# A change to a kernel

A Trainium2 kernel in Tile for eight cores. Each change is traced through the code before it is run; then its result is given, and at the end why.

## The inputs

From the reference program:

~~~python
kernel_name = 'mk_decoder_postln_d1_seqx_r4_aee5e3'
~~~

The reference program's inputs, by name, type and shape, before any split over the cores:

~~~text
x: bfloat16 [8, 256, 256]
ctx_1024: bfloat16 [8, 256, 256]
L0_attn_A_log: bfloat16 [256, 16]
L0_attn_W_B: bfloat16 [16, 256]
L0_attn_W_C: bfloat16 [256, 16]
L0_attn_D_skip: bfloat16 [256]
L0_attn_log_dt: bfloat16 [256]
L0_attn_W_in: bfloat16 [512, 256]
L0_attn_b_in: bfloat16 [512]
L0_attn_W_out: bfloat16 [256, 256]
L0_attn_b_out: bfloat16 [256]
L0_attn_ln_g: bfloat16 [256]
L0_attn_ln_b: bfloat16 [256]
L0_xattn_igate_w: bfloat16 [8, 768]
L0_xattn_igate_b: bfloat16 [8]
L0_xattn_fgate_w: bfloat16 [8, 768]
L0_xattn_fgate_b: bfloat16 [8]
L0_xattn_norm_w: bfloat16 [256]
L0_ffn_gate_w: bfloat16 [6, 256]
L0_ffn_gate_b: bfloat16 [6]
L0_ffn_ew1: bfloat16 [6, 256, 256]
L0_ffn_ew2: bfloat16 [6, 256, 256]
L0_ffn_ew3: bfloat16 [6, 256, 256]
L0_ffn_fc1: bfloat16 [256, 256]
L0_ffn_fc2: bfloat16 [256, 256]
L0_ffn_fc3: bfloat16 [256, 256]
~~~

## The kernel

This version passes the check below. Lines that stand in the diff are not repeated here, as marked.

~~~python
import math
import numpy as np
import concourse.bass as bass
import concourse.tile as tile
from concourse import mybir
BF = mybir.dt.bfloat16
FH = mybir.dt.float16
F32 = mybir.dt.float32
ALU = mybir.AluOpType
AF = mybir.ActivationFunctionType
X = mybir.AxisListType.X
def input_shard_spec():
    b = (("core_a", "core_b", "hbm"), None, None)
    return {"x": b, "ctx_1024": b}
def _consts():
    import ml_dtypes
    p = np.arange(128)
    bf = ml_dtypes.bfloat16
    h16 = np.float16
    cat = lambda *a: np.concatenate([np.ascontiguousarray(x).view(np.uint16) for x in a], 1).view(bf)
    idn = (p[:, None] == p[None, :]).astype(np.float32)
    flip = ((p[:, None] // 32 == p[None, :] // 32) & (p[:, None] % 32 + p[None, :] % 32 == 31)).astype(h16)
    tau = np.concatenate([-8.0 * np.arange(32), -1.0 * np.arange(8)])[None, :].repeat(128, 0)
    dm = np.zeros((128, 4, 16))
    for g in range(4):
        dm[p, g, 4 * g + p // 32] = 1.0
    caus = (np.arange(32)[None, :] + p[:, None] % 32 >= 31).astype(h16)
    one = cat(idn.astype(bf), flip, tau.astype(bf), dm.reshape(128, 64).astype(bf), caus)
    up = (np.arange(256)[None, :] >= p[:, None]).astype(h16)
# ... lines 30 to 36 stand in the diff
    V, S, P, T = nc.vector, nc.scalar, nc.gpsimd, nc.tensor
    I = {k.replace("L0_", ""): v for k, v in ins.items()}
    out = outs[0]
    scratch = nc.dram_tensor("toep_scratch", [32 + 16 * 256], FH)
    c1, c2, c3 = _consts()
# ... lines 42 to 48 stand in the diff
            return pp.tile(shape, dt, name=name, tag="ps")
# ... lines 50 to 56 stand in the diff
            (recv,) = cc.sems
            cc.remote_dma_broadcast_einops(every[:], mine, remote_sem=recv, repeat="R p f -> S p R f")
            cc.wait_inc(recv, 16, acquire=[every[:]])
        nc.sync.dma_start(
# ... lines 61 to 67 stand in the diff
        t = cp.tile(shape, dt, name=name)
        q.dma_start(out=t[:], in_=src)
        return t
    tokv = lambda a: a[0, :, :].rearrange("(c p) d -> p c d", p=128)
    mat = lambda a: a[:, :].rearrange("(c p) d -> p c d", p=128)
    S.preload_act_table_set("natural_log_exp_and_others")
    alog = load(Q, "alog", [128, 2, 16], I["attn_A_log"][:, :].rearrange("(c p) s -> p c s", p=128))
# ... lines 75 to 105 stand in the diff
    dmask = cst[:, 296:360].rearrange("p (g s) -> p g s", g=4)
    caus = cst[:, 360:392].bitcast(FH)
    idh = cst2[:, 0:128].bitcast(FH)
    idn = cst2[:, 128:256].bitcast(FH)
    upw = cst2[:, 256:512].bitcast(FH)
    neg = cst2[:, 512:640]
    two = cst2[:, 640:768]
    hmask = cst2[:, 768:772]
    def cpy(e, o, i):
        if e is S:
            S.copy(out=o, in_=i)
        else:
            e.tensor_copy(out=o, in_=i)
    def tr_mat(e, src, o, pool=None):
        pt = (pool or ps2)([128, 2, 256], BF, "tr_ps")
        for dc in range(2):
            for oc in range(2):
                T.transpose(pt[:, dc, oc * 128 : oc * 128 + 128], src[:, oc, dc * 128 : dc * 128 + 128], idb)
        cpy(e, o, pt[:])
    order = [6, 0, 1, 2, 3, 4, 5]
    wT = {e: cp.tile([128, 3, 2, 256], BF, name=f"wT{e}") for e in order}
    todo = [(e, k) for e in order for k in range(3)]
    def fill(*engs, pool=None):
        for e in engs:
            if todo:
                i, k = todo.pop(0)
# ... lines 132 to 138 stand in the diff
    def ln_rs(mv, name):
        rs = sb([128, 2], F32, name + "_rs")
        S.activation(out=rs[:], in_=mv[:, :, 1], func=AF.Ln, bias=eps5[:])
        S.activation(out=rs[:], in_=rs[:], func=AF.Exp, scale=-0.5)
        return rs
    def ln_stat(mv, c, src, name):
        st = sb([128, 6], F32, f"{name}{c}_st")
        V.bn_stats(out=st[:], in_=src)
        return lambda: V.bn_aggr(out=mv[:, c, :], in_=st[:])
    def ln_stats(mv, srcs, name):
        for f in [ln_stat(mv, c, s, name) for c, s in enumerate(srcs)]:
            f()
    def ln_apply(o, src, mv, rs, c):
        V.tensor_scalar(out=o, in0=src, scalar1=mv[:, c, 0:1], scalar2=rs[:, c : c + 1], op0=ALU.subtract, op1=ALU.mult)
    eps5 = cp.tile([128, 1], F32, name="eps5")
    V.memset(eps5[:], 1e-5)
    ones16 = cp.tile([128, 16], F32, name="ones16")
    V.memset(ones16[:], 1.0 / 256)
    big = cp.tile([8, 256], BF, name="big")
    V.memset(big[:], 3e38)
    lg8 = cp.tile([128, 2, 8], F32, name="lg8")
# ... lines 160 to 172 stand in the diff
    earg = sb([128, 2, 16, 40], F32, "earg")
    pta = sb([128, 2, 16, 32], FH, "pta")
    ptb = sb([128, 2, 16, 8], FH, "ptb")
    V.tensor_scalar(out=lac[:, :, 16], in0=ldt[:], scalar1=math.log(1e-4), scalar2=0.0, op0=ALU.max, op1=ALU.min)
    V.scalar_tensor_tensor(out=lac[:, :, 0:16], in0=alog[:], scalar=30.0, in1=lac[:, :, 16:17].to_broadcast([128, 2, 16]), op0=ALU.min, op1=ALU.add)
    S.activation(out=ela[:], in_=lac[:], func=AF.Exp)
    V.tensor_scalar(out=ela[:, :, 0:16], in0=ela[:, :, 0:16], scalar1=-math.log(1e-8), scalar2=1e-8, op0=ALU.min, op1=ALU.max)
    for c in range(2):
        (V, P)[c].tensor_tensor(
            out=earg[:, c],
            in0=ela[:, c, 0:16].unsqueeze(2).to_broadcast([128, 16, 40]),
            in1=tau.unsqueeze(1).to_broadcast([128, 16, 40]),
            op=ALU.mult,
        )
    ln_stats(mv0, [x_sb[:, 0, :], x_sb[:, 1, :]], "ln0")
    S.activation(out=pta[:, 0], in_=earg[:, 0, :, 0:32], func=AF.Exp)
# ... lines 189 to 194 stand in the diff
            T.matmul(aps_[:, g], pta[:, c, 4 * g : 4 * g + 4, :], ptb[:, c, 4 * g : 4 * g + 4, :], start=c == 0 and g == 0, stop=c == 1, skip_group_check=True)
    a_sb = sb([128, 4, 8], FH, "a_sb")
    for s in range(4):
# ... lines 198 to 225 stand in the diff
            T.transpose(xps[:, dc, c * 128 : c * 128 + 128], xh[:, c, dc * 128 : dc * 128 + 128], flp)
    xnT = sb([128, 2, 256], FH, "xnT")
    for dc in range(2):
        V.tensor_scalar(out=xnT[:, dc, :], in0=xps[:, dc, :], scalar1=vc[:, dc, LG : LG + 1], scalar2=vc[:, dc, LB : LB + 1], op0=ALU.mult, op1=ALU.add)
    xpT = sb([128, 2, 256], FH, "xpT")
    zT = sb([128, 2, 256], FH, "zT")
    xpr = sb([128, 2, 8, 4, 32], FH, "xpr")
    def proj(m):
        q = ps([128, 2, 256], F32, f"xz{m}")
        for ec in range(2):
            for dc in range(2):
# ... lines 237 to 247 stand in the diff
    cps = ps([128, 2, 256], BF, "cps")
# ... lines 249 to 257 stand in the diff
            T.matmul(bps[:, j, :], xpr[:, dc, j], wbT[:, dc, :], start=dc == 0, stop=dc == 1)
    bm = sb([128, 8, 4, 16], FH, "bm")
    for k in range(2):
        js = slice(4 * k, 4 * k + 4)
# ... lines 262 to 278 stand in the diff
    dtm = sb([16, 1], F32, "dtm")
    V.tensor_copy(out=dtm[:], in_=dps[:])
    wps2 = ps([16, 256], BF, "wps2")
    for c in range(2):
        T.transpose(wps2[:, c * 128 : c * 128 + 128], wc[:, c, :], idb)
    wcT = sb([16, 256], BF, "wcT")
    V.tensor_copy(out=wcT[:], in_=wps2[:])
    woutT = cp.tile([128, 2, 256], BF, name="woutT")
    tr_mat(V, wout, woutT[:], ps)
    gps = ps([128, 6, 16], BF, "gps")
    for k in range(6):
# ... lines 290 to 312 stand in the diff
            out=kTm[:, dc],
            in0=ctxT[:, dc, :].unsqueeze(1).to_broadcast([128, 4, 256]),
# ... lines 315 to 320 stand in the diff
    for c in range(2):
        P.tensor_tensor(
            out=vaug[:, c, :, 0:32],
            in0=ctx[:, c, :].rearrange("p (h e) -> p h e", h=8),
# ... lines 325 to 374 stand in the diff
        for c in range(2):
            T.matmul(hp[:, c, :], yz[:, dc, c * 128 : c * 128 + 128], woutT[:, dc, :], start=False, stop=dc == 1, skip_group_check=True)
# ... lines 377 to 386 stand in the diff
    gu = sb([128, 2, 16], F32, "gu")
    for c in range(2):
        V.scalar_tensor_tensor(out=gu[:, c, :], in0=sw_g[:], scalar=nb1[:, c : c + 1], in1=cg[:, c, :], op0=ALU.mult, op1=ALU.add)
    for c in range(2):
        V.scalar_tensor_tensor(out=ga[:, c, :], in0=hg[:, c, :], scalar=rs1[:, c : c + 1], in1=gu[:, c, :], op0=ALU.mult, op1=ALU.add)
# ... lines 392 to 628 stand in the diff
~~~

## The check

Each version is built for the chip and then run in the instruction-level simulator with its race detector on. The run must end, and the outputs must be finite and agree with the reference within bounds. A version can fail by a data race, a semaphore race, a deadlock, NaN or inf, wrong values, a read of memory that it has not written, or a refusal by the build. The simulator fills memory that was never written with NaN and refuses most reads of bytes that still belong to an earlier tile. Tile gives a tile its slot at its first write; tiles of one tag take their slots in the order in which the code first writes them, while other ready work may be reordered; a deadlock over slots is found when the kernel is built.

## Change 1, to the kernel above

~~~diff
--- before.py
+++ after.py
@@ -30,7 +30,11 @@
     neg = np.where(p[None, :] >= p[:, None], 0.0, -30000.0).astype(bf)
     hm = (p[:, None] // 32 == np.arange(4)[None, :]).astype(bf)
     two = cat(idn.astype(h16), -idn.astype(h16), up, neg, (2 * idn).astype(bf), hm)
-    s8 = np.repeat(np.eye(8), 128, axis=1).astype(bf)
+    s8 = np.zeros((40, 2048))
+    s8[0:8, 0:1024] = np.repeat(np.eye(8), 128, axis=1)
+    s8[0:8, 1024:2048] = -s8[0:8, 0:1024]
+    s8[32:40, 1024:2048] = -s8[0:8, 0:1024]
+    s8 = s8.astype(bf)
     return one, two, s8
 def kernel(tc, ins, outs):
     nc = tc.nc
@@ -42,7 +46,7 @@
     c1d, c2d, c3d = (nc.inline_tensor(c, f"kconst{i}") for i, c in enumerate((c1, c2, c3)))
     with tc.sbuf_pool(name="cst", bufs=1) as cp, tc.sbuf_pool(name="wrk", bufs=1) as wp, tc.sbuf_pool(
         name="rot", bufs=3
-    ) as rp, tc.psum_pool(name="ps", bufs=6) as pp, tc.psum_pool(name="pf", bufs=2) as pf:
+    ) as rp, tc.psum_pool(name="ps", bufs=5) as pp, tc.psum_pool(name="pf", bufs=2) as pf, tc.psum_pool(name="pj", bufs=1) as pj:
         def sb(shape, dt, name):
             return wp.tile(shape, dt, name=name)
         def ps(shape, dt, name):
@@ -50,7 +54,7 @@
         def ps2(shape, dt, name):
             return pf.tile(shape, dt, name=name, tag="pf")
         with tc.manual_schedule():
-            o_sb = body(nc, tc, I, scratch, (c1d, c2d, c3d), cp, sb, rp, ps, ps2)
+            o_sb = body(nc, tc, I, scratch, (c1d, c2d, c3d), cp, sb, rp, ps, ps2, pj)
         every = cp.tile([128, 8, 512], BF, name="every")
         mine = o_sb[:].rearrange("p c d -> p (c d)")
         with tc.collective(replica_groups=[list(range(8))], shared_outs=[every[:]], sems=1) as cc:
@@ -61,7 +65,7 @@
             out=out[:, :, :].rearrange("r (c p) d -> p r c d", p=128),
             in_=every[:].rearrange("p r (c d) -> p r c d", c=2),
         )
-def body(nc, tc, I, scratch, cdram, cp, sb, rp, ps, ps2):
+def body(nc, tc, I, scratch, cdram, cp, sb, rp, ps, ps2, pj):
     V, S, P, T = nc.vector, nc.scalar, nc.gpsimd, nc.tensor
     Q, A = nc.sync, nc.scalar
     def load(q, name, shape, src, dt=BF):
@@ -75,31 +79,24 @@
     ldt = load(Q, "ldt", [128, 2], I["attn_log_dt"][:].rearrange("(c p) -> p c", p=128))
     x_sb = load(Q, "x_sb", [128, 2, 256], tokv(I["x"]))
     cst = load(Q, "cst", [128, 392], cdram[0][:, :])
-    vec = cp.tile([6, 256], BF, name="vec")
+    vec = cp.tile([5, 256], BF, name="vec")
     for i, n in enumerate(["attn_ln_g", "attn_ln_b", "attn_D_skip"]):
         P.dma_start(out=vec[i : i + 1, :], in_=I[n][:].unsqueeze(0))
     P.dma_start(out=vec[3:5, :], in_=I["attn_b_in"][:].rearrange("(r d) -> r d", r=2))
-    P.dma_start(out=vec[5:6, :], in_=I["attn_b_out"][:].unsqueeze(0))
     win = load(Q, "win", [128, 4, 256], mat(I["attn_W_in"]))
     wb = load(Q, "wb", [16, 256], I["attn_W_B"][:, :])
-    ctx = load(Q, "ctx", [128, 2, 256], tokv(I["ctx_1024"]))
     cst2 = load(Q, "cst2", [128, 772], cdram[1][:, :])
-    wout = load(Q, "wout", [128, 2, 256], mat(I["attn_W_out"]))
-    wc = load(Q, "wc", [128, 2, 16], I["attn_W_C"][:, :].rearrange("(c p) s -> p c s", p=128))
-    gw = cp.tile([16, 768], BF, name="gw")
-    Q.dma_start(out=gw[0:8, :], in_=I["xattn_igate_w"][:, :])
-    Q.dma_start(out=gw[8:16, :], in_=I["xattn_fgate_w"][:, :])
     zpad = cp.tile([1, 32], FH, name="zpad")
     V.memset(zpad[:], 0.0)
     Q.dma_start(out=scratch[0:32].unsqueeze(0), in_=zpad[:])
+    ctx = load(Q, "ctx", [128, 2, 256], tokv(I["ctx_1024"]))
+    wc = load(Q, "wc", [128, 2, 16], I["attn_W_C"][:, :].rearrange("(c p) s -> p c s", p=128))
+    wout = load(Q, "wout", [128, 2, 256], mat(I["attn_W_out"]))
     ew = [[None] * 3 for _ in range(7)]
-    for k in range(3):
-        ew[6][k] = load(Q, f"fc{k}", [128, 2, 256], mat(I[f"ffn_fc{k + 1}"]))
-    def load_ew(e):
-        for k in range(3):
-            ew[e][k] = load(Q, f"ew{k}_{e}", [128, 2, 256], I[f"ffn_ew{(1, 3, 2)[k]}"][e, :, :].rearrange("(c p) d -> p c d", p=128))
-    load_ew(0)
-    load_ew(1)
+    def load_ew(e, ks=(0, 1, 2)):
+        for k in ks:
+            src = mat(I[f"ffn_fc{k + 1}"]) if e == 6 else I[f"ffn_ew{(1, 3, 2)[k]}"][e, :, :].rearrange("(c p) d -> p c d", p=128)
+            ew[e][k] = load(Q, f"ew{k}_{e}", [128, 2, 256], src)
     idb = cst[:, 0:128]
     flp = cst[:, 128:256].bitcast(FH)
     tau = cst[:, 256:296]
@@ -132,7 +129,7 @@
                 tr_mat(e, ew[i][k], wT[i][:, k], pool)
     jk = cp.tile([128, 512], BF, name="jk")
     V.memset(jk[:], 0.0)
-    jp = ps2([128, 512], F32, "jp")
+    jp = pj.tile([128, 512], F32, name="jp")
     def warm(n):
         for _ in range(n):
             T.matmul(jp[:], jk[:, 0:128], jk[:], start=True, stop=True)
@@ -160,13 +157,15 @@
     V.memset(lg8[:], -1e30)
     lnb = sb([128, 1], F32, "lnb")
     V.memset(lnb[:], 0.5 * math.log(32.0))
+    ngs = cp.tile([40, 256], BF, name="ngs")
+    V.memset(ngs[:], 0.0)
     avg = cp.tile([128, 128], BF, name="avg")
     V.memset(avg[:], 1.0 / 128)
-    vaug = sb([128, 2, 8, 33], FH, "vaug")
-    V.memset(vaug[:], 1.0)
+    vaug = sb([128, 2, 8, 65], FH, "vaug")
+    V.memset(vaug[:, :, :, 32], 1.0)
     onesb = cp.tile([128, 128], BF, name="onesb")
     V.memset(onesb[:], 1.0)
-    warm(4)
+    warm(9)
     mv0 = sb([128, 2, 2], F32, "ln0_mv")
     lac = sb([128, 2, 17], F32, "lac")
     ela = sb([128, 2, 17], F32, "ela")
@@ -189,6 +188,13 @@
     S.activation(out=ptb[:, 0], in_=earg[:, 0, :, 32:40], func=AF.Exp)
     S.activation(out=pta[:, 1], in_=earg[:, 1, :, 0:32], func=AF.Exp)
     S.activation(out=ptb[:, 1], in_=earg[:, 1, :, 32:40], func=AF.Exp)
+    winT = cp.tile([128, 2, 2, 256], BF, name="winT")
+    tr_mat(V, win[:, 0:2, :], winT[:, 0], ps)
+    wps = ps([128, 2, 16], BF, "wps")
+    for c in range(2):
+        T.transpose(wps[:, c, :], wb[:, c * 128 : c * 128 + 128], idb[0:16, 0:16])
+    wbT = sb([128, 2, 16], BF, "wbT")
+    V.tensor_copy(out=wbT[:], in_=wps[:])
     aps_ = ps([128, 4, 4, 8], F32, "aps")
     for c in range(2):
         for g in range(4):
@@ -198,28 +204,26 @@
         r = slice(32 * s, 32 * s + 32)
         V.tensor_scalar(out=a_sb[r], in0=aps_[r, :, s, :], scalar1=1.0 / 256, scalar2=None, op0=ALU.mult)
     Q.dma_start(out=bass.AP(scratch, 32, [[8, 128], [1024, 4], [1, 8]]), in_=a_sb[:])
+    gw = cp.tile([16, 768], BF, name="gw")
+    Q.dma_start(out=gw[0:8, :], in_=I["xattn_igate_w"][:, :])
+    Q.dma_start(out=gw[8:16, :], in_=I["xattn_fgate_w"][:, :])
+    load_ew(6)
     toep = cp.tile([128, 4, 256], FH, name="toep")
     for s in range(4):
         Q.dma_start(out=toep[32 * s : 32 * s + 32], in_=bass.AP(scratch, 256 * s + 1, [[1, 32], [1024, 4], [1, 256]]))
-    for e in range(2, 6):
+    for e in range(6):
         load_ew(e)
+    vps = ps([128, 2, 6], BF, "vps")
+    for c in range(2):
+        T.transpose(vps[:, c, 0:5], vec[:, c * 128 : c * 128 + 128], idb[0:5, 0:5])
+    vc = sb([128, 2, 5], F32, "vcols")
+    V.tensor_copy(out=vc[:], in_=vps[:, :, 0:5])
+    LG, LB, DSK, BI0, BI1 = range(5)
     rs0 = ln_rs(mv0, "ln0")
     xh = sb([128, 2, 256], FH, "xh")
     for c in range(2):
         ln_apply(xh[:, c, :], x_sb[:, c, :], mv0, rs0, c)
-    vps = ps([128, 2, 6], BF, "vps")
-    for c in range(2):
-        T.transpose(vps[:, c, :], vec[:, c * 128 : c * 128 + 128], idb[0:6, 0:6])
-    vc = sb([128, 2, 6], F32, "vcols")
-    V.tensor_copy(out=vc[:], in_=vps[:])
-    LG, LB, DSK, BI0, BI1, BO = range(6)
-    winT = cp.tile([128, 2, 2, 256], BF, name="winT")
-    tr_mat(V, win[:, 0:2, :], winT[:, 0], ps)
-    wps = ps([128, 2, 16], BF, "wps")
-    for c in range(2):
-        T.transpose(wps[:, c, :], wb[:, c * 128 : c * 128 + 128], idb[0:16, 0:16])
-    wbT = sb([128, 2, 16], BF, "wbT")
-    V.tensor_copy(out=wbT[:], in_=wps[:])
+    vec2 = cp.tile([128, 2], BF, name="vec2")
     xps = ps([128, 2, 256], FH, "xps")
     for c in range(2):
         for dc in range(2):
@@ -237,11 +241,11 @@
                 T.matmul(q[:, ec, :], winT[:, m, dc, ec * 128 : ec * 128 + 128], xnT[:, dc, :], start=dc == 0, stop=dc == 1)
         return q
     q = proj(0)
-    tr_mat(S, win[:, 2:4, :], winT[:, 1], ps)
     b = vc[:, :, BI0 : BI0 + 1]
     V.tensor_scalar(out=xpT[:, 0, :], in0=q[:, 0, :], scalar1=b[:, 0], scalar2=None, op0=ALU.add)
     S.activation(out=xpT[:, 1, :], in_=q[:, 1, :], func=AF.Identity, bias=b[:, 1])
     S.preload_act_table_set("silu_and_others")
+    tr_mat(S, win[:, 2:4, :], winT[:, 1], ps)
     for dc in range(2):
         V.tensor_copy(out=xpr[:, dc], in_=xpT[:, dc, :].rearrange("p (j t) -> p j t", j=8).unsqueeze(2).to_broadcast([128, 8, 4, 32]))
     ctxT = sb([128, 2, 256], BF, "ctxT")
@@ -249,9 +253,7 @@
     for c in range(2):
         for dc in range(2):
             T.transpose(cps[:, dc, c * 128 : c * 128 + 128], ctx[:, c, dc * 128 : dc * 128 + 128], idb)
-    V.tensor_copy(out=ctxT[:], in_=cps[:])
-    q = proj(1)
-    fill(S, S, pool=ps)
+    warm(1)
     bps = ps([128, 8, 16], F32, "bps")
     for j in range(8):
         for dc in range(2):
@@ -262,17 +264,11 @@
         V.tensor_tensor(
             out=bm[:, js], in0=bps[:, js, :].unsqueeze(2).to_broadcast([128, 4, 4, 16]),
             in1=dmask.unsqueeze(1).to_broadcast([128, 4, 4, 16]), op=ALU.mult)
+    V.tensor_copy(out=ctxT[:], in_=cps[:])
+    q = proj(1)
     for ec in range(2):
         S.activation(out=zT[:, ec, :], in_=q[:, ec, :], func=AF.Silu, bias=vc[:, ec, BI1 : BI1 + 1])
     S.preload_act_table_set("natural_log_exp_and_others")
-    xTp = ps([128, 2, 256], BF, "xTp")
-    for c in range(2):
-        for dc in range(2):
-            T.transpose(xTp[:, dc, c * 128 : c * 128 + 128], x_sb[:, c, dc * 128 : dc * 128 + 128], idb)
-    xT2 = sb([128, 2, 256], BF, "xT2")
-    V.tensor_scalar(out=xT2[:], in0=xTp[:], scalar1=2.0, scalar2=None, op0=ALU.mult)
-    bcol = sb([128, 2], BF, "bcol")
-    V.tensor_copy(out=bcol[:], in_=vc[:, :, BO])
     dps = ps([16, 1], F32, "dps")
     for c in range(2):
         T.matmul(dps[:], ones16[:], ela[:, c, 16:17], start=c == 0, stop=c == 1)
@@ -290,23 +286,26 @@
         T.transpose(gps[:, k, :], gw[:, k * 128 : k * 128 + 128], idb[0:16, 0:16])
     gwT = sb([128, 6, 16], BF, "gwT")
     V.tensor_copy(out=gwT[:], in_=gps[:])
-    gxp = ps([128, 3, 16], F32, "gxp")
-    for ec in range(2):
-        for oc in range(2):
-            T.matmul(gxp[:, ec, :], wout[:, oc, ec * 128 : ec * 128 + 128], gwT[:, oc, :], start=oc == 0, stop=oc == 1)
-    for oc in range(2):
-        T.matmul(gxp[:, 2, :], onesb[:], gwT[:, oc, :], start=oc == 0, stop=oc == 1)
-    gx = sb([128, 2, 16], FH, "gx")
-    V.tensor_copy(out=gx[:], in_=gxp[:, 0:2, :])
-    sw_g = sb([128, 16], F32, "sw_g")
-    V.tensor_copy(out=sw_g[:], in_=gxp[:, 2, :])
+    xTp = ps([128, 2, 256], BF, "xTp")
+    for c in range(2):
+        for dc in range(2):
+            T.transpose(xTp[:, dc, c * 128 : c * 128 + 128], x_sb[:, c, dc * 128 : dc * 128 + 128], idb)
+    xT2 = sb([128, 2, 256], BF, "xT2")
+    V.tensor_scalar(out=xT2[:], in0=xTp[:], scalar1=2.0, scalar2=None, op0=ALU.mult)
+    bcol = sb([128, 2], BF, "bcol")
+    V.tensor_copy(out=bcol[:], in_=vec2[:])
+    fill(V, S, V)
+    P.dma_start(out=vec2[:], in_=I["attn_b_out"][:].rearrange("(c p) -> p c", p=128))
     dd = sb([128, 2, 128], FH, "dd")
     for c in range(2):
         P.tensor_scalar(out=dd[:, c, :], in0=idh, scalar1=vc[:, c, DSK : DSK + 1], scalar2=None, op0=ALU.mult)
     bout = load(P, "bout", [128, 256], I["attn_b_out"][:].partition_broadcast(128))
+    nw = load(P, "nw", [128, 256], I["xattn_norm_w"][:].partition_broadcast(128))
     gbias = cp.tile([128, 16], BF, name="gbias")
     P.dma_start(out=gbias[:, 0:8], in_=I["xattn_igate_b"][:].partition_broadcast(128))
     P.dma_start(out=gbias[:, 8:16], in_=I["xattn_fgate_b"][:].partition_broadcast(128))
+    sel = cp.tile([40, 2, 8, 128], BF, name="sel")
+    P.dma_start(out=sel[:].rearrange("p k h t -> p (k h t)"), in_=cdram[2][:, :])
     kTm = sb([128, 2, 4, 256], BF, "kTm")
     for dc in range(2):
         P.tensor_tensor(
@@ -315,6 +314,21 @@
             in1=hmask.unsqueeze(2).to_broadcast([128, 4, 256]),
             op=ALU.mult,
         )
+    yp = ps([128, 2, 256], F32, "yp")
+    hp = ps([128, 2, 256], F32, "hp")
+    hg = ps([128, 2, 16], F32, "hg")
+    xm = ps([16, 256], F32, "xm")
+    for dc in range(2):
+        T.matmul(yp[:, dc, :], dd[:, dc, :], xpT[:, dc, :], start=dc == 0, stop=False, skip_group_check=True)
+    for c in range(2):
+        T.matmul(hp[:, c, :], two, x_sb[:, c, :], start=c == 0, stop=False, skip_group_check=True)
+        T.matmul(hp[:, c, :], avg[:], bout[:], start=False, stop=False, skip_group_check=True)
+    warm(4)
+    V.tensor_tensor(out=toep[:, :, 0:32], in0=toep[:, :, 0:32], in1=caus.unsqueeze(1).to_broadcast([128, 4, 32]), op=ALU.mult)
+    for j in range(8):
+        w = 256 - 32 * j
+        for g in range(4):
+            T.matmul(xm[:, 32 * j : 256], bm[:, j, g, :], toep[:, g, 0:w], start=j == 0 and g == 0, stop=j == 7 and g == 3, skip_group_check=True)
     vsum = sb([128, 2, 8], F32, "vsum")
     V.tensor_reduce(out=vsum[:], in_=ctx[:].rearrange("p c (h e) -> p c h e", h=8), axis=X, op=ALU.add)
     V.tensor_scalar(out=vsum[:], in0=vsum[:], scalar1=1.0 / 32, scalar2=None, op0=ALU.mult)
@@ -325,50 +339,40 @@
             in1=vsum[:, c, :].unsqueeze(2).to_broadcast([128, 8, 32]),
             op=ALU.subtract,
         )
-    sel = cp.tile([8, 8, 128], BF, name="sel")
-    P.dma_start(out=sel[:].rearrange("p h t -> p (h t)"), in_=cdram[2][:, :])
+    for c in range(2):
+        P.tensor_tensor(out=vaug[:, c, :, 33:65], in0=vaug[:, c, :, 0:32], in1=nw[:].rearrange("p (h e) -> p h e", h=8), op=ALU.mult)
     mgw = load(P, "mgw", [6, 256], I["ffn_gate_w"][:, :])
-    nw = load(P, "nw", [128, 256], I["xattn_norm_w"][:].partition_broadcast(128))
     mgb = load(P, "mgb", [128, 6], I["ffn_gate_b"][:].partition_broadcast(128))
-    fill(V, S, V, S, pool=ps)
-    cgp = ps([128, 2, 16], F32, "cgp")
-    for c in range(2):
-        for k in range(4):
-            T.matmul(cgp[:, c, :], ctxT[:, k % 2, c * 128 : c * 128 + 128], gwT[:, 2 + k, :], start=k == 0, stop=k == 3)
-    cg = sb([128, 2, 16], F32, "cg")
-    V.tensor_tensor(out=cg[:], in0=cgp[:], in1=gbias[:].unsqueeze(1).to_broadcast([128, 2, 16]), op=ALU.add)
-    fill(V, V, V, pool=ps)
-    yp = ps([128, 2, 256], F32, "yp")
-    hp = ps([128, 2, 256], F32, "hp")
-    hg = ps([128, 2, 16], F32, "hg")
-    xm = ps([16, 256], F32, "xm")
-    for dc in range(2):
-        T.matmul(yp[:, dc, :], dd[:, dc, :], xpT[:, dc, :], start=dc == 0, stop=False, skip_group_check=True)
-    for c in range(2):
-        T.matmul(hp[:, c, :], two, x_sb[:, c, :], start=c == 0, stop=False, skip_group_check=True)
-        T.matmul(hp[:, c, :], avg[:], bout[:], start=False, stop=False, skip_group_check=True)
+    fill(S, V, S)
     for c in range(2):
         for dc in range(2):
             T.matmul(hg[:, c, :], xT2[:, dc, c * 128 : c * 128 + 128], gwT[:, dc, :], start=c == 0 and dc == 0, stop=False, skip_group_check=True)
             T.matmul(hg[:, c, :], bcol[:, dc : dc + 1].to_broadcast([128, 128]), gwT[:, dc, :], start=False, stop=False, skip_group_check=True)
-    warm(6)
-    V.tensor_tensor(out=toep[:, :, 0:32], in0=toep[:, :, 0:32], in1=caus.unsqueeze(1).to_broadcast([128, 4, 32]), op=ALU.mult)
-    for j in range(8):
-        w = 256 - 32 * j
-        for g in range(4):
-            T.matmul(xm[:, 32 * j : 256], bm[:, j, g, :], toep[:, g, 0:w], start=j == 0 and g == 0, stop=j == 7 and g == 3, skip_group_check=True)
+    gxp = ps([128, 5, 16], F32, "gxp")
+    for ec in range(2):
+        for oc in range(2):
+            T.matmul(gxp[:, ec, :], wout[:, oc, ec * 128 : ec * 128 + 128], gwT[:, oc, :], start=oc == 0, stop=oc == 1)
+    for oc in range(2):
+        T.matmul(gxp[:, 2, :], onesb[:], gwT[:, oc, :], start=oc == 0, stop=oc == 1)
+    for c in range(2):
+        for k in range(4):
+            T.matmul(gxp[:, 3 + c, :], ctxT[:, k % 2, c * 128 : c * 128 + 128], gwT[:, 2 + k, :], start=k == 0, stop=k == 3)
+    gx = sb([128, 2, 16], FH, "gx")
+    sw_g = sb([128, 16], F32, "sw_g")
+    cg = sb([128, 2, 16], F32, "cg")
     rev = lambda a: a.rearrange("p (c t) -> p c t", c=8)[:, :, ::-1]
     fwd = lambda a: a.rearrange("p (c t) -> p c t", c=8)
     xmT = sb([16, 256], FH, "xmT")
     V.tensor_scalar(out=rev(xmT[:]), in0=fwd(xm[:]), scalar1=dtm[:, 0:1], scalar2=None, op0=ALU.mult)
-    fill(S, S, pool=ps)
-    warm(2)
+    V.tensor_copy(out=gx[:], in_=gxp[:, 0:2, :])
+    V.tensor_copy(out=sw_g[:], in_=gxp[:, 2, :])
+    V.tensor_tensor(out=cg[:], in0=gxp[:, 3:5, :], in1=gbias[:].unsqueeze(1).to_broadcast([128, 2, 16]), op=ALU.add)
     yz = sb([128, 2, 256], FH, "yz")
     for dc in range(2):
         T.matmul(yp[:, dc, :], wcT[:, dc * 128 : dc * 128 + 128], xmT[:], start=False, stop=True, skip_group_check=True)
+    fill(S)
     for dc in range(2):
         V.tensor_tensor(out=rev(yz[:, dc, :]), in0=fwd(yp[:, dc, :]), in1=fwd(zT[:, dc, :]), op=ALU.mult)
-    warm(1)
     x1h = sb([128, 2, 256], FH, "x1h")
     mv1 = sb([128, 2, 2], F32, "ln1_mv")
     for dc in range(2):
@@ -377,10 +381,10 @@
     for dc in range(2):
         for c in range(2):
             T.matmul(hg[:, c, :], yz[:, dc, c * 128 : c * 128 + 128], gx[:, dc, :], start=False, stop=dc == 1, skip_group_check=True)
+    fill(S)
+    warm(7)
     ln_stats(mv1, [hp[:, 0, :], hp[:, 1, :]], "ln1")
-    fill(S, S, pool=ps)
     rs1 = ln_rs(mv1, "ln1")
-    warm(8)
     nb1 = sb([128, 2], F32, "nb1")
     V.scalar_tensor_tensor(out=nb1[:], in0=mv1[:, :, 0], scalar=-1.0, in1=rs1[:], op0=ALU.mult, op1=ALU.mult)
     ga = sb([128, 2, 16], F32, "ga")
@@ -392,237 +396,289 @@
     S.activation(out=x1h[:, 1, :], in_=hp[:, 1, :], func=AF.Identity, scale=rs1[:, 1:2], bias=nb1[:, 1:2])
     fa = sb([128, 2, 8], F32, "fa")
     V.scalar_tensor_tensor(out=fa[:], in0=ga[:, :, 8:16], scalar=-1.0, in1=ga[:, :, 8:16], op0=ALU.mult, op1=ALU.max)
+    i16 = sb([128, 2, 8], FH, "i16")
+    V.tensor_copy(out=i16[:], in_=ga[:, :, 0:8])
     ln_apply(x1h[:, 0, :], hp[:, 0, :], mv1, rs1, 0)
     S.activation(out=fa[:], in_=fa[:], func=AF.Exp, scale=-1.0)
     S.activation(out=fa[:], in_=fa[:], func=AF.Ln, bias=1.0)
-    i16 = sb([128, 2, 8], FH, "i16")
-    V.tensor_copy(out=i16[:], in_=ga[:, :, 0:8])
+    fill(S)
     lf = sb([128, 2, 8], FH, "lf")
     V.scalar_tensor_tensor(out=lf[:], in0=ga[:, :, 8:16], scalar=0.0, in1=fa[:], op0=ALU.min, op1=ALU.subtract)
+    gtp = ps([8, 256], F32, "gtp")
+    T.matmul(gtp[:, 0:128], i16[:, 0, :], idn, start=True, stop=False, skip_group_check=True)
+    T.matmul(gtp[:, 128:256], i16[:, 1, :], idn, start=False, stop=False, skip_group_check=True)
     qT = sb([128, 2, 256], FH, "qT")
-    qps = [ps([128, 256], FH, f"qps{dc}") for dc in range(2)]
+    qps = [ps2([128, 256], FH, f"qps{dc}") for dc in range(2)]
     for c in (1, 0):
         for dc in range(2):
             T.transpose(qps[dc][:, c * 128 : c * 128 + 128], x1h[:, c, dc * 128 : dc * 128 + 128], idh)
+    T.matmul(gtp[:, 0:256], lf[:, 0, :], upw, start=False, stop=False, skip_group_check=True)
+    T.matmul(gtp[:, 128:256], lf[:, 1, :], upw[:, 0:128], start=False, stop=True, skip_group_check=True)
     S.copy(out=qT[:, 0, :], in_=qps[0][:])
     V.tensor_copy(out=qT[:, 1, :], in_=qps[1][:])
-    C0 = sb([128, 8, 256], FH, "C0")
-    C1 = sb([128, 8, 128], FH, "C1")
-    UN = [((0, 1), 0), ((2, 3), 0), ((0, 1, 2, 3), 1), ((4, 5), 0), ((6, 7), 0), ((4, 5, 6, 7), 1)]
-    kps, dps_ = {}, {}
+    nm = sb([8, 256], BF, "nm")
+    V.tensor_tensor_scan(out=nm[:], data0=gtp[:], data1=big[:], initial=3e38, op0=ALU.min, op1=ALU.min)
+    S.copy(out=ngs[0:8, :], in_=gtp[:])
+    V.tensor_tensor(out=ngs[32:40, :], in0=gtp[:], in1=ngs[0:8, :], op=ALU.subtract)
+    UN = [(0, 0, 0), (4, 0, 0), (0, 0, 1), (0, 1, 1), (4, 0, 1), (4, 1, 1)]
+    kps, dps_, Cs = {}, {}, {}
     def pre(u):
-        hs, jc = UN[u]
-        t0 = jc * 128
-        kp = kps[u] = ps([128, len(hs), 256 - t0], F32, f"kp{u}")
-        for i, h in enumerate(hs):
-            T.matmul(kp[:, i, :], kTm[:, h // 4, h % 4, t0 : t0 + 128], qT[:, h // 4, t0:256], start=True, stop=True)
-    def pre2(u):
-        hs, jc = UN[u]
-        dp = dps_[u] = ps([128, len(hs), 256 - jc * 128], F32, f"dp{u}")
-        for i, h in enumerate(hs):
-            T.matmul(dp[:, i, 0:128], idb, neg, start=i == 0, stop=False, skip_group_check=True)
+        h0, jc, tc_ = UN[u]
+        kp = kps[u] = ps([128, 4, 128], F32, f"kp{u}")
+        for i in range(4):
+            h = h0 + i
+            T.matmul(kp[:, i, :], kTm[:, h // 4, h % 4, jc * 128 : jc * 128 + 128], qT[:, h // 4, tc_ * 128 : tc_ * 128 + 128], start=True, stop=True)
+    def mask(u):
+        h0, jc, tc_ = UN[u]
+        dps_[u] = ps([128, 4, 128], F32, f"dp{u}")
+        if jc == tc_:
+            T.matmul(dps_[u][:], idb, neg.unsqueeze(1).to_broadcast([128, 4, 128]), start=True, stop=False, skip_group_check=True)
     def main(u):
-        hs, jc = UN[u]
-        t0 = jc * 128
-        for i, h in enumerate(hs):
-            T.matmul(dps_[u][:, i, :], sel[:, h, :], nm[:, t0:256], start=False, stop=True, skip_group_check=True)
+        h0, jc, tc_ = UN[u]
+        dp = dps_[u]
+        for i in range(4):
+            T.matmul(dp[:, i, :], sel[0:8, 0, h0 + i, :], nm[:, tc_ * 128 : tc_ * 128 + 128], start=i == 0 and jc != tc_, stop=False, skip_group_check=True)
+        T.matmul(dp[:], ngs[:, jc * 128 : jc * 128 + 128], sel[:, 1, h0 : h0 + 4, :], start=False, stop=True, skip_group_check=True)
     def fin(u):
-        hs, jc = UN[u]
-        D = rp.tile([128, len(hs), 256 - jc * 128], FH, name="D", tag=f"D{jc}")
-        for i, h in enumerate(hs):
-            S.activation(out=D[:, i, :], in_=dps_[u][:, i, :], func=AF.Exp, bias=g[:, jc, h : h + 1])
-        V.tensor_tensor(out=(C0, C1)[jc][:, hs[0] : hs[0] + len(hs), :], in0=kps[u][:], in1=D[:], op=ALU.mult)
-    gf = ps([128, 304], F32, "gf")
-    gtp, fps, mnp = gf[0:8, 0:256], gf[:, 256:272].rearrange("p (c h) -> p c h", c=2), gf[:, 272:288].rearrange("p (c h) -> p c h", c=2)
-    T.matmul(gtp[:, 0:128], i16[:, 0, :], idn, start=True, stop=False, skip_group_check=True)
-    T.matmul(gtp[:, 128:256], i16[:, 1, :], idn, start=False, stop=False, skip_group_check=True)
-    T.matmul(gtp[:, 0:256], lf[:, 0, :], upw, start=False, stop=False, skip_group_check=True)
-    T.matmul(gtp[:, 128:256], lf[:, 1, :], upw[:, 0:128], start=False, stop=True, skip_group_check=True)
-    fq = ps2([128, 2, 8], F32, "fq")
+        D = rp.tile([128, 4, 128], FH, name="D", tag="D")
+        S.activation(out=D[:], in_=dps_[u][:], func=AF.Exp)
+        C = Cs[u] = sb([128, 4, 128], FH, f"C{u}")
+        V.tensor_tensor(out=C[:], in0=kps[u][:], in1=D[:], op=ALU.mult)
+    fq = ps([128, 2, 8], F32, "fq")
     T.matmul(fq[:, 0, :], upw[:, 0:128], lf[:, 0, :], start=True, stop=True)
     T.matmul(fq[:, 1, :], upw[:, 0:128], lf[:, 1, :], start=True, stop=False)
     T.matmul(fq[:, 1, :], upw[:, 128:256], lf[:, 0, :], start=False, stop=True)
-    pre(0)
-    pre2(0)
-    pre(1)
-    pre2(1)
-    nm = sb([8, 256], BF, "nm")
-    V.tensor_tensor_scan(out=nm[:], data0=gtp, data1=big[:], initial=3e38, op0=ALU.min, op1=ALU.min)
-    g = sb([128, 2, 8], F32, "g")
     fcum = sb([128, 2, 8], F32, "fcum")
     S.copy(out=fcum[:], in_=fq[:])
-    V.tensor_tensor(out=g[:], in0=ga[:, :, 0:8], in1=fcum[:], op=ALU.subtract)
+    mask(0)
+    pre(0)
+    mask(1)
+    pre(1)
+    main(0)
+    main(1)
+    fin(0)
+    mnp = ps2([128, 2, 8], BF, "mnp")
+    for c in range(2):
+        T.transpose(mnp[:, c, :], nm[:, c * 128 : c * 128 + 128], idb[0:8, 0:8])
+    nfl = sb([128, 2, 8], F32, "nfl")
+    V.tensor_tensor(out=nfl[:], in0=mnp[:], in1=fcum[:], op=ALU.subtract)
+    fill(S)
+    pre(2)
+    mask(2)
+    main(2)
+    fin(1)
+    S.activation(out=nfl[:], in_=nfl[:], func=AF.Exp, bias=lnb[:])
+    eps_n = 1e-6 * math.sqrt(32.0)
     x2h = sb([128, 2, 256], FH, "x2h")
-    eps_n = 1e-6 * math.sqrt(32.0)
-    hw = sb([128, 2, 8, 32], F32, "hw")
-    nfl = sb([128, 2, 8], F32, "nfl")
-    hT = {}
-    def hmm(hg):
-        H = hT[hg] = ps2([128, 2, 4, 33], F32, f"hT{hg}")
+    mv2 = sb([128, 2, 2], F32, "ln2_mv")
+    rs2 = sb([128, 2], F32, "ln2_rs")
+    hT, na, co_, hw_ = {}, {}, {}, {}
+    def hmm(c, half, pool):
+        H = hT[c, half] = pool([128, 4, 65], F32, f"hT{c}{half}")
         for i in range(4):
-            h = hg * 4 + i
-            T.matmul(H[:, 0, i, :], C0[:, h, 0:128], vaug[:, 0, h, :], start=True, stop=True)
-            T.matmul(H[:, 1, i, :], C0[:, h, 128:256], vaug[:, 0, h, :], start=True, stop=False)
-            T.matmul(H[:, 1, i, :], C1[:, h, :], vaug[:, 1, h, :], start=False, stop=True)
-    co_, N_, ssq_ = {}, {}, {}
-    def norm1(hg):
-        H = hT[hg]
-        hs = slice(hg * 4, hg * 4 + 4)
-        sq = sb([128, 2, 4, 32], F32, f"sq{hg}")
-        S.activation(out=sq[:], in_=H[:, :, :, 0:32], func=AF.Square)
-        N = sb([128, 2, 4], F32, f"N{hg}")
-        V.tensor_tensor(out=N[:], in0=H[:, :, :, 32], in1=nfl[:, :, hs], op=ALU.max)
-        V.scalar_tensor_tensor(out=N[:], in0=H[:, :, :, 32], scalar=-1.0, in1=N[:], op0=ALU.mult, op1=ALU.max)
-        V.tensor_scalar(out=N[:], in0=N[:], scalar1=eps_n, scalar2=None, op0=ALU.add)
-        V.tensor_tensor(out=N[:], in0=N[:], in1=N[:], op=ALU.mult)
-        ssq = sb([128, 2, 4], F32, f"ssq{hg}")
-        V.tensor_reduce(out=ssq[:], in_=sq[:], axis=X, op=ALU.add)
-        co = co_[hg] = sb([128, 2, 4], F32, f"co{hg}")
-        V.scalar_tensor_tensor(out=co[:], in0=N[:], scalar=32e-5, in1=ssq[:], op0=ALU.mult, op1=ALU.add)
-    def norm2(hg):
-        co = co_[hg]
+            h = half * 4 + i
+            if c == 0:
+                T.matmul(H[:, i, :], Cs[half][:, i, :], vaug[:, 0, h, :], start=True, stop=True)
+            else:
+                T.matmul(H[:, i, :], Cs[2 + 2 * half][:, i, :], vaug[:, 0, h, :], start=True, stop=False)
+                T.matmul(H[:, i, :], Cs[3 + 2 * half][:, i, :], vaug[:, 1, h, :], start=False, stop=True)
+    def n1(c, half):
+        if half == 0:
+            na[c] = sb([128, 8], F32, f"na{c}"), sb([128, 8, 32], F32, f"sq{c}"), sb([128, 8], F32, f"ssq{c}")
+        a, sq, ssq = na[c]
+        H = hT[c, half]
+        hs = slice(4 * half, 4 * half + 4)
+        S.activation(out=sq[:, hs, :], in_=H[:, :, 0:32], func=AF.Square)
+        V.tensor_tensor(out=a[:, hs], in0=H[:, :, 32], in1=nfl[:, c, hs], op=ALU.max)
+        V.scalar_tensor_tensor(out=a[:, hs], in0=H[:, :, 32], scalar=-1.0, in1=a[:, hs], op0=ALU.mult, op1=ALU.max)
+        V.tensor_reduce(out=ssq[:, hs], in_=sq[:, hs, :], axis=X, op=ALU.add)
+    def n2(c):
+        a, sq, ssq = na[c]
+        co = co_[c] = sb([128, 8], F32, f"co{c}")
+        V.tensor_scalar(out=a[:], in0=a[:], scalar1=eps_n, scalar2=None, op0=ALU.add)
+        V.tensor_tensor(out=a[:], in0=a[:], in1=a[:], op=ALU.mult)
+        V.scalar_tensor_tensor(out=co[:], in0=a[:], scalar=32e-5, in1=ssq[:], op0=ALU.mult, op1=ALU.add)
         S.activation(out=co[:], in_=co[:], func=AF.Ln, scale=1.0 / 32)
         S.activation(out=co[:], in_=co[:], func=AF.Exp, scale=-0.5)
-    def norm3(hg):
-        hs = slice(hg * 4, hg * 4 + 4)
-        hn = sb([128, 2, 4, 32], F32, f"hn{hg}")
-        V.tensor_tensor(out=hn[:], in0=hT[hg][:, :, :, 0:32], in1=co_[hg][:].unsqueeze(3).to_broadcast([128, 2, 4, 32]), op=ALU.mult)
-        nwv = nw[:].rearrange("p (h e) -> p h e", h=8)[:, hs].unsqueeze(1).to_broadcast([128, 2, 4, 32])
-        E = P if hg == 0 else V
-        E.tensor_tensor(out=hn[:], in0=hn[:], in1=nwv, op=ALU.mult)
-        E.tensor_tensor(out=hw[:, :, hs], in0=hn[:], in1=x1h[:].rearrange("p c (h e) -> p c h e", h=8)[:, :, hs], op=ALU.add)
-    main(0)
-    main(1)
-    pre(2)
-    pre2(2)
-    main(2)
-    fin(0)
-    pre(3)
-    pre2(3)
-    main(3)
-    fin(1)
-    mnp = ps2([128, 2, 8], BF, "mnp")
-    for c in range(2):
-        T.transpose(mnp[:, c, :], nm[:, c * 128 : c * 128 + 128], idb[0:8, 0:8])
-    V.tensor_tensor(out=nfl[:], in0=mnp[:], in1=fcum[:], op=ALU.subtract)
-    pre(4)
-    pre2(4)
-    main(4)
-    fin(2)
-    S.activation(out=nfl[:], in_=nfl[:], func=AF.Exp, bias=lnb[:])
-    pre(5)
-    pre2(5)
-    main(5)
-    hmm(0)
-    fin(3)
-    norm1(0)
-    fin(4)
-    norm2(0)
-    fin(5)
-    norm3(0)
-    hmm(1)
-    norm1(1)
-    norm2(1)
-    norm3(1)
-    mps = ps([128, 2, 6], BF, "mps")
+    def n3(c):
+        hw = hw_[c] = sb([128, 8, 32], F32, f"hw{c}")
+        for half in range(2):
+            hs = slice(4 * half, 4 * half + 4)
+            V.tensor_tensor(out=hw[:, hs, :], in0=hT[c, half][:, :, 33:65], in1=co_[c][:, hs].unsqueeze(2).to_broadcast([128, 4, 32]), op=ALU.mult)
+        V.tensor_tensor(out=hw[:], in0=hw[:], in1=x1h[:, c, :].rearrange("p (h e) -> p h e", h=8), op=ALU.add)
+        ln_stat(mv2, c, hw[:].rearrange("p h e -> p (h e)"), "ln2")()
+    def n4(c):
+        S.activation(out=rs2[:, c : c + 1], in_=mv2[:, c, 1:2], func=AF.Ln, bias=eps5[:])
+        S.activation(out=rs2[:, c : c + 1], in_=rs2[:, c : c + 1], func=AF.Exp, scale=-0.5)
+        ln_apply(x2h[:, c, :], hw_[c][:].rearrange("p h e -> p (h e)"), mv2, rs2, c)
+    x2T = sb([128, 2, 2, 128], FH, "x2T")
+    ge = sb([128, 2, 6], BF, "ge")
+    geT = sb([6, 2, 128], BF, "geT")
+    gbc = sb([128, 2, 6, 128], BF, "gbc")
+    sg = sb([128, 2, 6], F32, "sg")
+    sr = sb([128, 2, 6], F32, "sr")
+    st = sb([128, 2, 6], F32, "st")
+    top = sb([128, 2, 8], F32, "top")
+    mk = sb([128, 2, 6], F32, "mk")
+    sw = sb([128, 2], F32, "sw")
+    lps_ = {}
+    def x2t(c, e):
+        xp = ps([128, 2, 128], FH, f"x2p{c}")
+        for dc in range(2):
+            T.transpose(xp[:, dc, :], x2h[:, c, dc * 128 : dc * 128 + 128], idh)
+        cpy(e, x2T[:, c], xp[:])
+        lps = ps2([128, 6], F32, f"lps{c}")
+        for dc in range(2):
+            T.matmul(lps[:], x2T[:, c, dc, :], mgT[:, dc, :], start=dc == 0, stop=dc == 1)
+        V.tensor_tensor(out=lg8[:, c, 0:6], in0=lps[:], in1=mgb[:], op=ALU.add)
+    def router1(c):
+        l = lg8[:, c, 0:6]
+        S.activation(out=st[:, c], in_=l, func=AF.Tanh, scale=0.5)
+        S.activation(out=sg[:, c], in_=l, func=AF.Silu)
+        V.max(out=top[:, c, :], in_=lg8[:, c, :])
+        V.tensor_scalar(out=sr[:, c], in0=l, scalar1=-1.0, scalar2=None, op0=ALU.min)
+        V.tensor_scalar(out=mk[:, c], in0=l, scalar1=top[:, c, 1:2], scalar2=None, op0=ALU.is_ge)
+        V.reciprocal(out=sr[:, c], in_=sr[:, c])
+        V.tensor_scalar(out=st[:, c], in0=st[:, c], scalar1=0.5, scalar2=0.5, op0=ALU.mult, op1=ALU.add)
+        V.tensor_tensor(out=sg[:, c], in0=sg[:, c], in1=sr[:, c], op=ALU.mult)
+        V.tensor_tensor(out=sg[:, c], in0=sg[:, c], in1=st[:, c], op=ALU.max)
+        V.tensor_tensor(out=mk[:, c], in0=mk[:, c], in1=sg[:, c], op=ALU.mult)
+        V.tensor_reduce(out=sw[:, c : c + 1], in_=mk[:, c], axis=X, op=ALU.add)
+        V.tensor_scalar(out=sw[:, c : c + 1], in0=sw[:, c : c + 1], scalar1=1e-8, scalar2=None, op0=ALU.add)
+        V.reciprocal(out=sw[:, c : c + 1], in_=sw[:, c : c + 1])
+        V.tensor_scalar(out=ge[:, c], in0=mk[:, c], scalar1=sw[:, c : c + 1], scalar2=None, op0=ALU.mult)
+    def router2(c):
+        geps = ps2([6, 128], BF, f"geps{c}")
+        T.transpose(geps[:], ge[:, c, :], idb)
+        V.tensor_copy(out=geT[:, c, :], in_=geps[:])
+        for k in range(2):
+            es = range(4 * k, min(4 * k + 4, 6))
+            gb = ps2([128, len(es), 128], F32, f"gb{c}{k}")
+            for i, e in enumerate(es):
+                T.matmul(gb[:, i, :], sel[0:6, 0, e, :], geT[:, c, :], start=True, stop=True)
+            S.copy(out=gbc[:, c, 4 * k : 4 * k + len(es), :], in_=gb[:])
+    yo, hh, hms = {}, {}, {}
+    def up(c, n):
+        e = order[n]
+        h = hh[c, n] = ps([128, 2, 2, 128], F32, f"h_{c}_{e}")
+        for k in range(2):
+            for ic in range(2):
+                for dc in range(2):
+                    T.matmul(h[:, k, ic, :], wT[e][:, k, dc, ic * 128 : ic * 128 + 128], x2T[:, c, dc, :], start=dc == 0, stop=dc == 1)
+    def act(c, n):
+        e = order[n]
+        sl = rp.tile([128, 2, 128], BF, name="sl", tag="sl")
+        S.activation(out=sl[:], in_=hh[c, n][:, 0], func=AF.Silu)
+        hm = hms[c, n] = rp.tile([128, 2, 128], BF, name="hm", tag="hm")
+        if e < 6:
+            sg_ = rp.tile([128, 2, 128], BF, name="sg_", tag="sg_")
+            (V if n >= 5 and c else P).tensor_tensor(out=sg_[:], in0=sl[:], in1=gbc[:, c, e, :].unsqueeze(1).to_broadcast([128, 2, 128]), op=ALU.mult)
+            sl = sg_
+        V.tensor_tensor(out=hm[:], in0=sl[:], in1=hh[c, n][:, 1], op=ALU.mult)
+    def down(c, n):
+        e = order[n]
+        if n == 0:
+            yo[c] = (ps2 if c else ps)([128, 256], F32, f"yo{c}")
+            T.matmul(yo[c][:], idh, x2h[:, c, :], start=True, stop=False)
+        for ic in range(2):
+            T.matmul(yo[c][:], hms[c, n][:, ic, :], wT[e][:, 2, ic, :], start=False, stop=n == 6 and ic == 1)
+    o_sb = sb([128, 2, 256], BF, "o_sb")
+    mv3 = sb([128, 2, 2], F32, "ln3_mv")
+    rs3 = sb([128, 2], F32, "ln3_rs")
+    def out_(c):
+        ln_stat(mv3, c, yo[c][:], "ln3")()
+        S.preload_act_table_set("natural_log_exp_and_others")
+        S.activation(out=rs3[:, c : c + 1], in_=mv3[:, c, 1:2], func=AF.Ln, bias=eps5[:])
+        S.activation(out=rs3[:, c : c + 1], in_=rs3[:, c : c + 1], func=AF.Exp, scale=-0.5)
+        if c == 0:
+            S.preload_act_table_set("silu_and_others")
+        ln_apply(o_sb[:, c, :], yo[c][:], mv3, rs3, c)
+    mps = ps2([128, 2, 6], BF, "mps")
     for c in range(2):
         T.transpose(mps[:, c, :], mgw[:, c * 128 : c * 128 + 128], idb[0:6, 0:6])
     mgT = sb([128, 2, 6], BF, "mgT")
     S.copy(out=mgT[:], in_=mps[:])
+    pre(3)
+    mask(3)
+    main(3)
     fill(S)
-    hwf = hw[:].rearrange("p c h e -> p c (h e)")
-    mv2 = sb([128, 2, 2], F32, "ln2_mv")
-    ln_stats(mv2, [hwf[:, 0, :], hwf[:, 1, :]], "ln2")
+    hmm(0, 0, ps2)
+    fin(2)
+    n1(0, 0)
+    pre(4)
+    mask(4)
+    main(4)
+    hmm(0, 1, ps2)
+    fin(3)
+    n1(0, 1)
+    n2(0)
+    pre(5)
+    mask(5)
+    main(5)
+    fin(4)
+    n3(0)
+    fin(5)
     fill(S, S)
-    rs2 = ln_rs(mv2, "ln2")
-    for c in range(2):
-        ln_apply(x2h[:, c, :], hwf[:, c, :], mv2, rs2, c)
-    fill(*[(V, S)[i % 2] for i in range(len(todo))])
-    x2ps = ps([128, 2, 256], FH, "x2ps")
-    for c in range(2):
-        for dc in range(2):
-            T.transpose(x2ps[:, dc, c * 128 : c * 128 + 128], x2h[:, c, dc * 128 : dc * 128 + 128], idh)
-    x2T = sb([128, 2, 256], FH, "x2T")
-    V.tensor_copy(out=x2T[:, 0, :], in_=x2ps[:, 0, :])
-    S.copy(out=x2T[:, 1, :], in_=x2ps[:, 1, :])
-    lps = ps([128, 2, 6], F32, "lps")
-    for c in range(2):
-        for dc in range(2):
-            T.matmul(lps[:, c, :], x2T[:, dc, c * 128 : c * 128 + 128], mgT[:, dc, :], start=dc == 0, stop=dc == 1)
-    V.tensor_tensor(out=lg8[:, :, 0:6], in0=lps[:], in1=mgb[:].unsqueeze(1).to_broadcast([128, 2, 6]), op=ALU.add)
-    sg = sb([128, 2, 6], F32, "sg")
-    V.tensor_scalar(out=sg[:], in0=lg8[:, :, 0:6], scalar1=-80.0, scalar2=-1.0, op0=ALU.max, op1=ALU.mult)
-    S.activation(out=sg[:], in_=sg[:], func=AF.Exp)
+    n4(0)
+    hmm(1, 0, ps)
+    hmm(1, 1, ps)
+    n1(1, 0)
+    n1(1, 1)
+    x2t(0, V)
+    n2(1)
+    fill(S, S)
+    up(0, 0)
+    n3(1)
+    up(0, 1)
+    n4(1)
     S.preload_act_table_set("silu_and_others")
-    yo = [ps2([128, 256], F32, f"yo{c}") for c in range(2)]
-    hh = {}
-    gbc = sb([128, 6, 256], BF, "gbc")
-    def up(n):
-        e = order[n]
-        hh[e] = []
-        for k in range(2):
-            h = ps([128, 2, 256], F32, f"h{k}_{e}")
-            for ic in range(2):
-                for dc in range(2):
-                    T.matmul(h[:, ic, :], wT[e][:, k, dc, ic * 128 : ic * 128 + 128], x2T[:, dc, :], start=dc == 0, stop=dc == 1)
-            hh[e].append(h)
-    hms = {}
-    def act(n):
-        e = order[n]
-        sl = rp.tile([128, 2, 256], BF, name="sl", tag="sl")
-        S.activation(out=sl[:], in_=hh[e][0][:], func=AF.Silu)
-        hm = hms[n] = rp.tile([128, 2, 256], BF, name="hm", tag="hm")
-        if e < 6:
-            sg_ = rp.tile([128, 2, 256], BF, name="sg_", tag="sg_")
-            (V if n >= 5 else P).tensor_tensor(out=sg_[:], in0=sl[:], in1=gbc[:, e, :].unsqueeze(1).to_broadcast([128, 2, 256]), op=ALU.mult)
-            sl = sg_
-        V.tensor_tensor(out=hm[:], in0=sl[:], in1=hh[e][1][:], op=ALU.mult)
-    def down(n):
-        e = order[n]
-        for c in range(2):
-            for ic in range(2):
-                T.matmul(yo[c][:], hms[n][:, ic, c * 128 : c * 128 + 128], wT[e][:, 2, ic, :], start=False, stop=n == 6 and ic == 1)
-    for c in range(2):
-        T.matmul(yo[c][:], idh, x2h[:, c, :], start=True, stop=False)
-    up(0)
-    up(1)
-    top = sb([128, 2, 8], F32, "top")
-    for c in range(2):
-        V.max(out=top[:, c, :], in_=lg8[:, c, :])
-    V.tensor_scalar(out=sg[:], in0=sg[:], scalar1=1.0, scalar2=None, op0=ALU.add)
-    V.reciprocal(out=sg[:], in_=sg[:])
-    mk = sb([128, 2, 6], F32, "mk")
-    V.tensor_tensor(out=mk[:], in0=lg8[:, :, 0:6], in1=top[:, :, 1:2].to_broadcast([128, 2, 6]), op=ALU.is_ge)
-    V.tensor_tensor(out=mk[:], in0=mk[:], in1=sg[:], op=ALU.mult)
-    sw = sb([128, 2], F32, "sw")
-    V.tensor_reduce(out=sw[:], in_=mk[:], axis=X, op=ALU.add)
-    V.tensor_scalar(out=sw[:], in0=sw[:], scalar1=1e-8, scalar2=None, op0=ALU.add)
-    V.reciprocal(out=sw[:], in_=sw[:])
-    ge = sb([128, 2, 6], BF, "ge")
-    V.tensor_tensor(out=ge[:], in0=mk[:], in1=sw[:].unsqueeze(2).to_broadcast([128, 2, 6]), op=ALU.mult)
-    geps = ps([6, 256], BF, "geps")
-    for c in range(2):
-        T.transpose(geps[:, c * 128 : c * 128 + 128], ge[:, c, :], idb)
-    geT = sb([6, 256], BF, "geT")
-    V.tensor_copy(out=geT[:], in_=geps[:])
-    act(0)
-    for k in range(3):
-        gb = ps([128, 2, 256], F32, f"gb{k}")
-        for i in range(2):
-            T.matmul(gb[:, i, :], sel[0:6, 2 * k + i, :], geT[:], start=True, stop=True)
-        cpy((S, V, S)[k], gbc[:, 2 * k : 2 * k + 2, :], gb[:])
-    up(2)
-    down(0)
-    for n in range(1, 7):
-        act(n)
-        if n + 2 < 7:
-            up(n + 2)
-        down(n)
-    S.preload_act_table_set("natural_log_exp_and_others")
-    o_sb = sb([128, 2, 256], BF, "o_sb")
-    mv3 = sb([128, 2, 2], F32, "ln3_mv")
-    ln_stats(mv3, [yo[0][:], yo[1][:]], "ln3")
-    rs3 = ln_rs(mv3, "ln3")
-    for c in range(2):
-        ln_apply(o_sb[:, c, :], yo[c][:], mv3, rs3, c)
+    fill(S, S)
+    up(0, 2)
+    router1(0)
+    act(0, 0)
+    x2t(1, V)
+    router2(0)
+    down(0, 0)
+    up(0, 3)
+    act(0, 1)
+    router1(1)
+    down(0, 1)
+    fill(V, S, V, S)
+    up(0, 4)
+    act(0, 2)
+    down(0, 2)
+    up(0, 5)
+    act(0, 3)
+    down(0, 3)
+    up(0, 6)
+    act(0, 4)
+    down(0, 4)
+    router2(1)
+    up(1, 0)
+    act(0, 5)
+    down(0, 5)
+    up(1, 1)
+    act(0, 6)
+    down(0, 6)
+    up(1, 2)
+    act(1, 0)
+    act(1, 1)
+    down(1, 0)
+    down(1, 1)
+    up(1, 3)
+    act(1, 2)
+    down(1, 2)
+    out_(0)
+    up(1, 4)
+    act(1, 3)
+    down(1, 3)
+    up(1, 5)
+    act(1, 4)
+    down(1, 4)
+    up(1, 6)
+    act(1, 5)
+    down(1, 5)
+    act(1, 6)
+    down(1, 6)
+    out_(1)
     return o_sb
~~~

### Trace

1. Hunks in diff order.
- `_consts`: `s8` grows from (8, 1024) to (40, 2048).
- Pools: tag "ps" goes from 6 to 5 bufs, "pf" stays at 2, a new pool `pj` has 1, and `pj` is passed to `body`.
- Loads: `vec` goes from 6 to 5 rows and loses `attn_b_out`; `gw` and the `ew` loads move later; `load_ew` also serves e == 6.
- `jp` moves to `pj`; new tile `ngs` [40, 256]; `vaug` goes to [128, 2, 8, 65]; `warm(9)`.
- `winT`, `wbT` and `vps` are reordered; `vc` has 5 columns; new tile `vec2` [128, 2].
- `tr_mat` of the second half, `ctxT` and `proj(1)` are reordered; `xTp`, `xT2` and `bcol` move later.
- `bcol` now copies `vec2`; `attn_b_out` is loaded into `vec2`; `nw` and `sel` are loaded earlier.
- `yp`, `hp`, `hg`, `xm` are opened earlier; `cgp` merges into `gxp` [128, 5, 16].
- The mLSTM part becomes units of [128, 4, 128] with `ngs`; the router and experts run per chunk `c`.

2. PSUM space. The new line has `bufs=5`, `bufs=2` and `bufs=1`, so 8 tiles of one bank each, and the Trainium skill gives 8 banks per partition. Sizes of the new tiles: `h_` is [128, 2, 2, 128] F32 = 512 * 4 = 2048 bytes; `kp` and `dp` 4 * 128 * 4 = 2048; `hT` 4 * 65 * 4 = 1040; `gb` at most 2048; `gtp` 1024; `jp` 2048. Every one fits one bank. Closed.

3. The constant and its consumer. `sel` is [40, 2, 8, 128]; flattened it has 2048 columns, and `cdram[2]` is (40, 2048). Plane 0 on partitions 0-7 is the eye; plane 1 on 0-7 and 32-39 is minus the eye; rows 8-31 are 0. In `main`, `ngs[:, ...]` has 40 partitions. `V.memset(ngs[:], 0.0)` covers all of them, `S.copy(out=ngs[0:8, :], in_=gtp[:])` fills the high part and the subtract fills 32-39 with the residue. The subtract has one PSUM input, `gtp`, and one SBUF input, so the rule of one PSUM tensor input holds. The bf16 pair restores `gtp` closely. Closed.

4. `vec` and `vc`. `vec` has rows 0-2 from the loop and 3-4 from `attn_b_in`, all five written. The transpose uses `idb[0:5, 0:5]` and writes `vps[:, c, 0:5]`; the copy reads `vps[:, :, 0:5]`. Column 5 of `vps` is never read. `LG, LB, DSK, BI0, BI1 = range(5)` matches the five rows, and `BO` has no remaining use. Closed.

5. `vaug`. Previously a memset of the whole tile gave the ones. Now `V.memset(vaug[:, :, :, 32], 1.0)` writes column 32, the P subtract writes 0:32, and the new P multiply writes 33:65 from 0:32 and `nw`. 32 + 1 + 32 = 65, so each column read by `hmm` has a writer. `nw` is loaded by the P queue before it. Closed.

6. `vec2`. Question: who writes its bytes before its first read? The tile appears at `vec2 = cp.tile([128, 2], BF, name="vec2")`, which writes nothing. The lines after it in code order, `xps`, `xnT`, `proj(0)`, `xpT`, `xpr`, `cps`, `warm(1)`, `bps`, `bm`, `ctxT`, `proj(1)`, `zT`, `dps`, `dtm`, `wps2`, `wcT`, `woutT`, `gps`, `gwT`, `xTp`, `xT2`, do not name it. The elided ranges there are covered by the diff's own hunks, so there is no unseen writer.

7. The first use is `V.tensor_copy(out=bcol[:], in_=vec2[:])`. Then come `fill(V, S, V)` and only after that `P.dma_start(out=vec2[:], in_=I["attn_b_out"][:].rearrange("(c p) -> p c", p=128))`. Dependencies are taken in the order in which the code issues accesses: the read comes first, so the later DMA gets a write-after-read edge and waits for the copy. It cannot supply the copy. The pool `cst` has `bufs=1`, and the name "vec2" is not reused, so no earlier tile of that tag lends values.

8. Could ready-work reordering put the DMA ahead of the copy? The write-after-read edge forbids it, and the body runs under `tc.manual_schedule()`. The copy therefore reads a tile with no write, on every schedule. A tile receives its slot at its first write, so at this read it has none, or its bytes are the NaN fill. Either way it is a read of never-written memory.

9. What follows if it ran on: `bcol` feeds `T.matmul(hg[:, c, :], bcol[:, dc : dc + 1].to_broadcast([128, 128]), ...)`, then `ga`, the gates and every output. NaN would spread, but the unwritten read comes before it.

10. Remaining slots of tag "ps". `yp`, `hp`, `hg`, `xm`, `gxp` take all five; the `fill(S, V, S)` there uses `pf`, so it adds none. `gtp` takes the slot that `xm` or another finished tile frees. `gtp`, `fq`, `dp0`, `kp0`, `dp1` fill five, and `kp1` follows the release of `gtp` (last read by the `ngs` subtract, issued before) or of `fq` (read by `fcum`). `dp2` and `kp2` follow `fin(0)`. No tile waits on a later reader.

11. Tag "pf". `hT00` and `hT01` hold both slots until `n3(0)`; the next `pf` user is `fill(S, S)`, after `n3(0)`. `hT10` and `hT11` are in "ps" with `x2p0`, `h_0_6` and `h_0_0`, five in all; `h_0_1` comes after `n3(1)`. `yo1` takes a `pf` slot only after `router2(1)`. Closed.

12. `mask` for jc != tc_ only declares `dp`; the first write is in `main`, with `start=i == 0 and jc != tc_`. The start clears the bits of the bank, and the other three heads overwrite their clear columns. Closed.

13. Weighing. The only fault found is the read of `vec2` ahead of its sole writer, certain on every schedule. It is met at `bcol`, before any numeric consequence. The forecast is a refusal of, or failure on, a read of memory never written.

Verdict before the run: it reads memory that it has not written, or goes out of bounds (chance of passing: 2 in 100).

### Result

The version read memory that it had not written, or went out of bounds.

~~~text
concourse.bass_interp.WorkerFailure: Worker process crashed during simulation: 1 (exit code 1), 2 (exit code 1), 3 (exit code 1), 4 (exit code 1), 5 (exit code 1), 6 (exit code 1), 7 (exit code 1), 8 (exit code 1)
Worker 1 raised RuntimeError: Attempt to read data for sbuf tensor vec2_290 (id: 72) accessed memory that's uninitialized
(The other workers' errors are in this exception's `raised`, and on stderr.)
~~~

## Trying a fix

Steps 6 to 8 found this fault: the message's `vec2_290` is `vec2`, uninitialized when `bcol` copies it ahead of its only load. The repair must issue that load before the copy; directly after the tile's declaration, it depends on no earlier result.

~~~diff
--- before.py
+++ after.py
@@ -225,4 +225,5 @@
         ln_apply(xh[:, c, :], x_sb[:, c, :], mv0, rs0, c)
     vec2 = cp.tile([128, 2], BF, name="vec2")
+    P.dma_start(out=vec2[:], in_=I["attn_b_out"][:].rearrange("(c p) -> p c", p=128))
     xps = ps([128, 2, 256], FH, "xps")
     for c in range(2):
@@ -296,5 +297,4 @@
     V.tensor_copy(out=bcol[:], in_=vec2[:])
     fill(V, S, V)
-    P.dma_start(out=vec2[:], in_=I["attn_b_out"][:].rearrange("(c p) -> p c", p=128))
     dd = sb([128, 2, 128], FH, "dd")
     for c in range(2):
~~~

The load becomes the first write of `vec2`, and the copy into `bcol` gains a read-after-write wait on it. The load fills all 128 by 2 elements and needs nothing from the Vector engine, so no cycle arises. It is moved, not added, so SBUF and PSUM totals stay. The build already succeeded; the remaining risk is a numerical or race fault that the early stop hid, in the rewritten gates, router or experts. Their index arithmetic holds, so a pass is likely. Chance of passing: 86 in 100.

The patched version passed the check.

The run confirms that `vec2` is loaded before the `bcol` copy reads it, and shows no second fault; the patched version was not run on a chip. The patch cures the fault, adds no order beyond the needed wait, and keeps the change whole. It only issues the load earlier in code order. Directly before the copy would also do in code order, though that was not run.

## Why change 1 failed

The rule is that a reader is supplied only by a write issued before it in code order. Tile tracks dependencies through each tile's access history, so a later DMA is at most ordered after the read. Before the change, `bcol` copied `vc[:, :, BO]`, taken from a loaded row of `vec`.

A chip would be harmed too: by the code's order, `bcol` would hold whatever bytes lay there instead of `attn_b_out`, and it enters `hg` and so the gates. That is not run.

The trace in hindsight. The forecast was right, and by the right cause; steps 6 to 8 decided it.

Step 11 misplaces one tile. `order` starts 6, 0, 1, so `up(0, 1)` writes `h_0_0`, and it stands after `n3(1)`. Until then `hT10`, `hT11`, `x2p0` and `h_0_6` are four tiles, not "five in all". The slip is harmless, since the count falls below the five slots.

Step 8 left open whether the tile lacks a slot or holds the fill; the result shows that the build went through and the simulator refused the read. Step 9's spread of NaN was not run. The conclusions of steps 10 and 11 on slots, and the mask start in step 12, agree with the pass of the patched version, which keeps those lines.

To carry over. When a change declares a tile in one place and loads it in another, find the first write of that tile in code order and check that it stands before the first read; a DMA issued later cannot feed an earlier reader.
